# A change to a kernel

A Trainium2 kernel in raw Bass. Each change is traced through the code before it is run; then its result is given, and at the end why.

## The inputs

From the reference program:

~~~python
kernel_name = 'mk_gnn_preln_d1_gnn_r64_c80b62'
~~~

The reference program's inputs, by name, type and shape:

~~~text
x: float32 [50000, 128]
src: int32 [12500]
dst: int32 [12500]
edge_attr_3: float32 [12500, 3]
edge_attr_32: float32 [12500, 32]
edge_attr_5: float32 [12500, 5]
L0_gnn_w_rs: float32 [32, 128]
L0_gnn_w_rp: float32 [32, 128]
L0_gnn_w_rd: float32 [32, 128]
L0_gnn_w_pp: float32 [128, 256]
L0_gnn_w_pd: float32 [128, 256]
L0_gnn_res_w1: float32 [5, 128, 128]
L0_gnn_res_b1: float32 [5, 128]
L0_gnn_res_w2: float32 [5, 128, 128]
L0_gnn_res_b2: float32 [5, 128]
L0_gnn_res_wout: float32 [5, 128, 128]
~~~

## The kernel

This version passes the check below. Parts that the changes do not touch are left out, as marked.

~~~python
import concourse.bass as bass
from concourse import mybir
from contextlib import ExitStack
class Step:
    def __init__(self, i, c, unroll, total):
        if isinstance(i, int):
            i, c = 0, i * unroll + c
        self.i, self.c, self.unroll, self.total = i, c, unroll, total
        self.peeled = isinstance(i, int)
    def live(self, lag=0):
        return not self.peeled or 0 <= self.c - lag < self.total
    def has(self, lag):
        return not self.peeled or self.c - lag >= 0
    def n(self, lag=0):
        return self.i * self.unroll + (self.c - lag)
    def slot(self, lag=0):
        return (self.c - lag) % self.unroll
    def uses(self, lag=0):
# ... lines 19 to 31 left out
def load_group(eng, by_src, er, nxt, s, start, V, R, TB, done):
    def tiles(dram_rows):
        return dram_rows.rearrange("(t r) w -> r t w", r=R)
    P = er.shape[0]
    W = by_src.shape[1]
    eng.dma_start(er[V:P, s, :, 0:W], tiles(by_src[bass.ds(start + 1, TB * R), :])).then_inc(done, 16)
    eng.dma_start(er[0:V, s, :, 0:W], tiles(by_src[bass.ds(start, TB * R), :])[0].partition_broadcast(V)).then_inc(done, 16)
# ... lines 39 to 44 left out
def gnn_kernel(nc, x, src, dst, attr3, attr32, attr5, w_rs, w_rp, w_rd, w_pp, w_pd,
# ... lines 46 to 50 left out
    P = 128
    N, F = x.shape
    E = src.shape[0]
    NRBF, NP3, ND5, NMLP = attr32.shape[1], attr3.shape[1], attr5.shape[1], w1.shape[0]
    EPS = 1e-5
    TB = 4
    BLOCK = TB * P
# ... lines 58 to 68 stand in the diff
    G = -(-(-(-E // R)) // TB)
    ROWS = G * TB * R
    C_P, C_ONE, C_D, C_RBF = 0, V, 2 * V, 3 * V
    KT = C_RBF + NRBF
    W = 2 + KT
    SRC_ROWS = max(ROWS + 2, P * T + 1)
    PAD = N
    LOW = 256
    xb_view = lambda row, dram: dram[row, :].rearrange("(p t) f -> p t f", t=TB)
    ctx = ExitStack()
    with ctx:
# ... lines 80 to 83 left out
        by_low = nc.dram_tensor("edges_by_low", [P * T, W], fp32, kind="Internal").ap()
        by_src = nc.dram_tensor("edges_by_src", [SRC_ROWS, W], fp32, kind="Internal").ap()
        ysum = nc.dram_tensor("node_sums", [N + P, F], fp32, kind="Internal").ap()
        ident = sb("ident", [P, P])
        ident_h = sb("ident_h", [P, P], bf16)
        before_h = sb("before_h", [P, P], bf16)
        ones_h = sb("ones_h", [P, P], bf16)
        digits_h = sb("digits_h", [P, LOW], bf16)
        column = sb("column", [P, LOW])
        part = sb("part", [P, 1])
        trash = sb("trash", [P, 1])
        is_real = sb("is_real", [P, 1])
        neghalf = sb("neghalf", [P, TB])
        unit = sb("unit", [V, TB, KT])
        p_rows = sb("p_rows", [P, 1])
        d_rows = sb("d_rows", [P, 1])
        below = sb("below", [P, 1])
        w1_sb = sb("w1_sb", [P, NMLP, F])
        w2_sb = sb("w2_sb", [P, NMLP, F])
        wo_sb = sb("wo_sb", [P, NMLP, F])
# ... lines 104 to 108 left out
        zeros = sb("zeros", [P, 4 * F])
        psum = [ctx.enter_context(nc.psum_tensor(f"bank{i}", [P, 512], fp32)) for i in range(8)]
# ... lines 111 to 113 left out
        stats = sb("stats", [P, 4, TB, 6])
# ... lines 115 to 128 left out
        def psb(name, shape, dt=fp32):
            return own.enter_context(nc.sbuf_tensor(name, shape, dt))
        def psem(name):
            return own.enter_context(nc.semaphore(name))
        pay = psb("pay", [P, T, W])
        st_src = psb("st_src", [P, T], i32)
# ... lines 135 to 139 left out
        digit_f = psb("digit_f", [P, T])
        onehot = psb("onehot", [P, T, LOW], bf16)
        counts_h = psb("counts_h", [P, LOW], bf16)
        total = psb("total", [P, LOW])
        upto = psb("upto", [P, LOW])
        base = psb("base", [P, LOW])
        picked = psb("picked", [P, CH, LOW], bf16)
        rank_f = psb("rank_f", [P, T])
        rank_i = psb("rank_i", [P, T], i32)
# ... lines 149 to 154 stand in the diff
        rnorm = psb("rnorm", [P, 2, 4 * TB])
        nbias = psb("nbias", [P, 2, 4 * TB])
        padrow = psb("padrow", [P, 3, W])
        leadrow = psb("leadrow", [1, W])
        groups = []
        at = P * T + 1
# ... lines 161 to 167 left out
        def load_parts(dram, tile, eng, s, per):
            n = 0
            cut = FULL_P // 16 * 16
            flat = dram.rearrange("e c -> (e c)") if len(dram.shape) == 2 else dram
            for lo, hi, size in ((0, cut, T), (cut, FULL_P, T), (FULL_P, FULL_P + 1, REST)):
                if hi > lo and size:
                    first = lo * T * per
                    eng.dma_start(tile[lo:hi, 0:size * per],
                                  flat[first:first + (hi - lo) * size * per].rearrange("(p c) -> p c", p=hi - lo)).then_inc(s, 16)
                    n += 1
            return n
# ... lines 179 to 197 stand in the diff
            stored = [sem(f"n_stored{i}") for i in range(4)]
            st_done, ln_done, xc_done, nrm_v, nrm_a = (sem("n_" + s) for s in (
                "stats_done", "norm_steps_done", "centred", "rectified_by_vector", "rectified_by_scalar"))
            xT_done, s1_done, a_done, s2_done, b_done, s3_done, o_done, row_done = (sem("n_" + s) for s in (
                "xT_done", "s1_done", "a_done", "s2_done", "b_done", "s3_done", "o_done", "row_done"))
# ... lines 203 to 210 stand in the diff
            s_scan = psem("scan_steps")
            def at(b):
                return slice(N - BLOCK, N) if b == NB - 1 else slice(b * BLOCK, (b + 1) * BLOCK)
# ... lines 214 to 234 stand in the diff
                        c = ps.chunk(k, half)
                        if c is not None:
                            return ps, c, half
                return None
            with nc.Block() as block:
                @block.sync
                def _(sp):
# ... lines 242 to 248 stand in the diff
                        s = b % 4
                        sp.wait_ge(row_done, b + 1)
# ... lines 251 to 279 stand in the diff
                            sp.dma_start(wr_sb[C_RBF:KT, 1, :], w_rd).then_inc(s_w2, 16)
                            sp.dma_start(wr_sb[C_RBF:KT, 2, :], w_rs).then_inc(s_w2, 16)
                        if k == 10:
                            sp.dma_start(by_src[0:1, :], leadrow[:, :]).then_inc(s_init, 16)
                            for row, parts, each in groups:
                                sp.dma_start(by_src[row:row + parts * each, :].rearrange("(p t) w -> p t w", t=each),
                                             padrow[0:parts, 0:each, :]).then_inc(s_init, 16)
# ... lines 287 to 308 stand in the diff
                            t = c * CH + j
                            nc.gpsimd.indirect_dma_start(
                                out=ps.dram, out_offset=bass.IndirectOffsetOnAxis(ap=rank_i[:, t:t + 1], axis=0),
                                in_=pay[:, t, :], in_offset=None).then_inc(s_scat[j], 16)
                    nc.gpsimd.iota(column[:, :], [[1, LOW]], base=0, channel_multiplier=0,
                                   allow_small_or_imprecise_dtypes=True)
# ... lines 315 to 321 stand in the diff
                    nc.gpsimd.memset(st32[:, :, :], 0.0).then_inc(s_staged, 1)
                    nc.gpsimd.memset(ones_h[:, :], 1.0)
                    nc.gpsimd.memset(earlier[:, :, :], 0.0).then_inc(s_cst, 1)
                    pool.wait_ge(s_cst, 2)
# ... lines 326 to 331 left out
                    nc.gpsimd.memset(nxt[:, :, :], 0).then_inc(s_cst, 1)
                    pool.wait_ge(s_cst, 3)
                    nc.gpsimd.memset(padrow[:, :, 0:1].bitcast(i32), PAD)
                    nc.gpsimd.memset(leadrow[:, 0:1].bitcast(i32), PAD + 1).then_inc(s_cst, 1)
# ... lines 336 to 342 stand in the diff
                    nc.gpsimd.tensor_copy(pay[:, :, 2 + C_P:2 + C_P + NP3], st3[:, :, :])
                    nc.gpsimd.tensor_copy(pay[:, :, 2 + C_D:2 + C_D + ND5], st5[:, :, :])
                    nc.gpsimd.tensor_copy(pay[:, :, 2 + C_RBF:W], st32[:, :, :])
                    nc.gpsimd.memset(er[:, :, :, W:2 + P], 0.0).then_inc(s_pay, 1)
                    pool.wait_ge(s_pay, 2)
                    for c in range(CHUNKS):
                        scatter(passes[0], c)
# ... lines 350 to 356 stand in the diff
                        scatter(passes[1], c)
# ... lines 358 to 363 stand in the diff
                @block.vector
                def _(dve):
                    def stats(b, lo, hi):
                        s = b % NX
                        if lo == 0:
                            dve.wait_ge(x_in[s], 16 * (b // NX + 1))
                        for j in range(lo, hi):
                            last = nc.vector.bn_stats(stat[:, b % 16, j, :], xin[:, s, j, :])
                        if hi == TB:
                            last.then_inc(st_done, 1)
                    def ln_part(B, part):
# ... lines 375 to 382 left out
                        if part == 0:
                            dve.wait_ge(st_done, b + n)
                            V_.tensor_tensor(t[1], st[:, :, 1], st[:, :, 4], ALU.subtract).then_inc(ln_done, 1)
                            V_.tensor_tensor(t[0], st[:, :, 1], st[:, :, 4], ALU.add).then_inc(ln_done, 1)
                            V_.tensor_tensor(t[2], st[:, :, 2], st[:, :, 5], ALU.add).then_inc(ln_done, 1)
                        elif part == 1:
                            after(2)
                            V_.tensor_tensor(t[1], t[1], t[1], ALU.mult).then_inc(ln_done, 1)
                            V_.tensor_scalar(mean, t[0], 0.5, None, ALU.mult).then_inc(ln_done, 1)
                            after(4)
                            V_.scalar_tensor_tensor(out=t[1], in0=t[1], scalar=F / 4.0, in1=t[2], op0=ALU.mult, op1=ALU.add).then_inc(ln_done, 1)
                        elif part == 2:
                            after(6)
                            V_.tensor_scalar(t[2], t[1], 1.0 / F, EPS, ALU.mult, ALU.add).then_inc(ln_done, 1)
                            V_.tensor_scalar(t[3], t[1], -0.5 / F, -0.5 * EPS, ALU.mult, ALU.add).then_inc(ln_done, 1)
                            after(7)
                            V_.tensor_single_scalar(t[4].bitcast(i32), t[2].bitcast(i32), 1, op=ALU.arith_shift_right).then_inc(ln_done, 1)
                        elif part == 3:
                            after(9)
                            V_.tensor_scalar(t[5].bitcast(i32), t[4].bitcast(i32), -1.0, float(0x5f3759df), ALU.mult, ALU.add).then_inc(ln_done, 1)
                            after(10)
                            V_.tensor_tensor(t[0], t[5], t[5], ALU.mult).then_inc(ln_done, 1)
                        elif part == 4:
                            after(11)
                            V_.tensor_tensor(t[0], t[0], t[3], ALU.mult).then_inc(ln_done, 1)
                            after(12)
                            V_.scalar_tensor_tensor(out=t[5], in0=t[0], scalar=1.5, in1=t[5], op0=ALU.add, op1=ALU.mult).then_inc(ln_done, 1)
                        elif part == 5:
                            after(13)
                            V_.tensor_tensor(t[0], t[5], t[5], ALU.mult).then_inc(ln_done, 1)
                            after(14)
                            V_.tensor_tensor(t[0], t[0], t[3], ALU.mult).then_inc(ln_done, 1)
                        elif part == 6:
                            after(15)
                            V_.scalar_tensor_tensor(out=t[5], in0=t[0], scalar=1.5, in1=t[5], op0=ALU.add, op1=ALU.mult).then_inc(ln_done, 1)
                            after(16)
                            V_.tensor_tensor(t[0], t[5], t[5], ALU.mult).then_inc(ln_done, 1)
                            after(17)
                            V_.tensor_tensor(t[0], t[0], t[3], ALU.mult).then_inc(ln_done, 1)
                        elif part == 7:
                            after(18)
# ... lines 424 to 435 stand in the diff
                            if b >= 4:
                                dve.wait_ge(xT_done, b - 3)
# ... lines 438 to 447 stand in the diff
                    def digits(ps):
                        n = ps.n
                        if n == 0:
                            dve.wait_ge(s_src, 16 * N_SRC)
                            nc.vector.tensor_single_scalar(digit_i[:, :], st_src[:, :], LOW - 1, op=ALU.bitwise_and).then_inc(s_digit, 1)
                        else:
                            dve.wait_ge(s_back, 16)
                            nc.vector.tensor_single_scalar(digit_i[:, :], pay[:, :, 0].bitcast(i32), LOW.bit_length() - 1,
# ... lines 456 to 476 stand in the diff
                        dve.wait_ge(s_scan, 2 * ps.n + 1)
                        nc.vector.tensor_tensor_scan(upto[:, :], total[:, :], zeros[:, 0:LOW], 0.0, ALU.add, ALU.add).then_inc(s_scan, 1)
                        dve.wait_ge(s_scan, 2 * ps.n + 2)
                        nc.vector.tensor_tensor(base[:, :], upto[:, :], total[:, :], ALU.subtract).then_inc(s_base, 1)
                    def picks(ps, c, half):
                        n = ps.n
                        dve.wait_ge(s_run, n * CHUNKS + c + 1)
                        for j in ((0, 1, 2, 3), (4, 5, 6))[half]:
                            t = c * CH + j
# ... lines 486 to 491 stand in the diff
                            dve.wait_ge(s_corr, n + 1)
                            nc.vector.scalar_tensor_tensor(out=rank_i[:, cols], in0=rank_f[:, cols], scalar=float(n), in1=corr[:, cols],
                                                           op0=ALU.add, op1=ALU.add).then_inc(s_rank, 1)
                    n_chain = [0]
                    def link(ins):
                        n_chain[0] += 1
                        ins.then_inc(s_dve, 1)
# ... lines 499 to 559 stand in the diff
                        if b < NB and TB - by_scalar(b) <= j < TB:
                            B = batch_of(b)
                            q, i, s = B % 2, (b - batches[B][0]) * TB + j, b % NX
                            act.wait_ge(ln_done, (B + 1) * LN_OPS)
                            if b >= 4:
                                act.wait_ge(xT_done, b - 3)
                            ins = nc.scalar.activation(xn[:, b % 4, j, :], xin[:, s, j, :], ACT.Relu,
# ... lines 567 to 583 stand in the diff
                                act.wait_ge(s_w, 16 * 5)
# ... lines 585 to 591 stand in the diff
                                act.wait_ge(o_done, k - 4)
                            nc.scalar.activation(s3[:, (k - 2) % 3, :], BANK_X[(k - 2) % 4][:, :], ACT.Silu,
                                                 bias=b2_sb[:, m:m + 1]).then_inc(s3_done, 1)
                        if 0 <= k - 3 < NB:
# ... lines 596 to 599 left out
                            nc.scalar.copy(rowout[:, b % 4, :, :].rearrange("p t f -> p (t f)"), BANK_O[:, :]).then_inc(row_done, 1)
                @block.tensor
# ... lines 602 to 612 stand in the diff
                        nc.tensor.matmul(BANK_COUNT[:, 0:LOW], ones_h[:, :], counts_h[:, :], start=True, **start).then_inc(s_total, 1)
                        nc.tensor.matmul(BANK_RUN[:, 0:LOW], before_h[:, :], counts_h[:, :], start=True, **start)
                    def running(ps, c):
                        pe.wait_ge(s_pick, (ps.n * CHUNKS + c) * CH)
                        for t in range((c - 1) * CH, c * CH):
                            last = nc.tensor.matmul(BANK_RUN[:, 0:LOW], ident_h[:, :], onehot[:, t, :], start=False, **start)
                        last.then_inc(s_run, 1)
# ... lines 620 to 626 stand in the diff
                            for j in range(TB):
                                last = nc.tensor.matmul(BANK_X[k % 4][:, j * P:(j + 1) * P], xn[:, k % 4, j, :], ident[:, :],
                                                        start=j == 0, stop=False, is_transpose=True, skip_group_check=True)
                            last.then_inc(xT_done, 1)
                        for ps in passes:
                            if k == ps.chunks:
                                pe.wait_ge(s_base, ps.n + 1)
                                nc.tensor.matmul(BANK_RUN[:, 0:LOW], ident[:, :], base[:, :], start=False, **start).then_inc(s_run, 1)
                            elif ps.chunk(k):
                                running(ps, ps.chunk(k))
                        if 0 <= k - 1 < NB:
                            pe.wait_ge(s1_done, k)
                            if k == 1:
                                pe.wait_ge(s_w, 16 * 5)
                            if k >= 2:
                                pe.wait_ge(s2_done, k - 1)
# ... lines 643 to 651 stand in the diff
                        if 0 <= k - 2 < NB:
                            pe.wait_ge(s2_done, k - 1)
                            nc.tensor.matmul(BANK_X[(k - 2) % 4][:, :], w2_sb[:, m, :], s2[:, (k - 2) % 3, :], start=False, stop=True,
                                             skip_group_check=True).then_inc(b_done, 1)
                        if 0 <= k - 3 < NB:
# ... lines 657 to 673 left out
        def final_stage():
# ... lines 675 to 679 left out
            with ExitStack() as own:
# ... lines 681 to 690 left out
                with nc.Block() as block:
                    @block.sync
                    def _(sp):
                        def load_x(k, lag):
                            if k.live(lag):
                                s = k.slot(lag)
                                if k.has(lag + 4):
                                    sp.wait_ge(row_done, k.n(lag + 3))
                                    alone(sp, passed)
                                sp.dma_start(xin[:, s, :, :], xb_view(rows_of(k)(lag), x)).then_inc(x_in[s], 16)
# ... lines 701 to 716 left out
                    def _(dve):
                        def body(k):
                            if k.live(3):
# ... lines 720 to 724 left out
                                nc.vector.tensor_tensor(rowout[:, q, :, :].rearrange("p t f -> p (t f)"), BANK_O[:, :],
                                                        xin[:, q, :, :].rearrange("p t f -> p (t f)"), ALU.add).then_inc(row_done, 1)
                        steps(dve, body)
                    @block.scalar
                    def _(act):
                        def silu1(k):
                            if k.live():
# ... lines 732 to 735 left out
                                nc.scalar.activation(s1[:, s, :], BANK_X[s][:, :], ACT.Silu).then_inc(s1_done, 1)
                        def silu2(k):
                            if k.live(1):
# ... lines 739 to 742 left out
                                nc.scalar.activation(s2[:, s, :], BANK_A[:, :], ACT.Silu, bias=b1_sb[:, m:m + 1]).then_inc(s2_done, 1)
                        def silu3(k):
                            if k.live(2):
# ... lines 746 to 749 left out
                                nc.scalar.activation(s3[:, s, :], BANK_X[s][:, :], ACT.Silu, bias=b2_sb[:, m:m + 1]).then_inc(s3_done, 1)
# ... lines 751 to 766 left out
                    def _(pe):
                        def body(k):
# ... lines 769 to 777 left out
                            if k.live(1):
# ... lines 779 to 782 left out
                                nc.tensor.matmul(BANK_A[:, :], w1_sb[:, m, :], s1[:, s, :], start=True, stop=True).then_inc(a_done, 1)
# ... lines 784 to 802 left out
def edge_phase(nc, env):
# ... lines 804 to 806 left out
    P, F, TB, V, R, G, KT, W, BLOCK, EPS = (env[n] for n in ("P", "F", "TB", "V", "R", "G", "KT", "W", "BLOCK", "EPS"))
    x, by_src, ysum, psum, sb = (env[n] for n in ("x", "by_src", "ysum", "psum", "sb"))
    ident, unit, trash, is_real, neghalf, zeros = (
        env[n] for n in ("ident", "unit", "trash", "is_real", "neghalf", "zeros"))
    w1_sb, w2_sb, wo_sb, b1_sb, b2_sb, wr_sb, wpp_sb, wpd_sb = (
# ... lines 812 to 814 left out
    xg, xn, stats, mv, ve, rstd, s1, s2, s3, urow = (
# ... lines 816 to 819 left out
    C_P, C_RBF, p_rows, d_rows = (env[n] for n in ("C_P", "C_RBF", "p_rows", "d_rows"))
# ... lines 821 to 839 left out
    with ExitStack() as own:
# ... lines 841 to 855 left out
        def nm(k, lag, m, plus=0):
# ... lines 857 to 863 left out
        with nc.Block() as block:
# ... lines 865 to 884 left out
            def _(pool):
                def carry_rows(k, lag):
# ... lines 887 to 891 left out
                    nc.gpsimd.tensor_copy(er[0:V, s, :, 2:W], unit[:, :, :]).then_inc(unit_done, 1)
# ... lines 893 to 901 left out
                def scale(k, lag):
                    if k.live(lag):
# ... lines 904 to 906 left out
                        nc.gpsimd.tensor_scalar(ve[:, s, :], mv[:, s, :, 1], EPS, None, ALU.add).then_inc(ve_done, 1)
                        pool.wait_ge(ve_done, k.n(lag - 1))
                        nc.gpsimd.tensor_tensor(rstd[:, s, :], ve[:, s, :], neghalf[:, :], ALU.pow).then_inc(rstd_done, 1)
                def add_row(k, j):
                    if previous(k, j):
# ... lines 912 to 916 left out
                        nc.gpsimd.indirect_dma_start(
                            out=ysum, out_offset=bass.IndirectOffsetOnAxis(ap=row_i[:, s, b:b + 1], axis=0),
                            in_=urow[:, b, 0, :], in_offset=None, compute_op=ALU.add).then_inc(added[b], 16)
                def all_sums(k, j):
                    if k.live(1):
# ... lines 922 to 925 left out
                        nc.gpsimd.tensor_tensor(allsum[:, j % 2, 0, :], prod[:, j % 2, 0, :], prod[:, j % 2, 1, :], ALU.add).then_inc(sum1_done, 1)
                        pool.wait_ge(sum1_done, nt(k, j, 1))
                        pool.wait_ge(ms_done, nt(k, j, 1))
                        nc.gpsimd.tensor_tensor(allsum[:, j % 2, 1, :], allsum[:, j % 2, 0, :], msg[:, s, j, :], ALU.add).then_inc(sum_done, 1)
# ... lines 930 to 949 left out
            def _(dve):
                def indices(k, lag):
# ... lines 952 to 963 left out
                    nc.vector.tensor_scalar(row_f[:, s, :], srcf[:, s, :], trash[:, 0:1], is_real[:, 0:1], ALU.subtract, ALU.mult).then_inc(idx_a, 1)
                    dve.wait_ge(idx_a, n)
                    nc.vector.tensor_tensor(nxtf[:, s, :], row_f[:, s, :], ends[:, s, :], ALU.mult).then_inc(idx_b, 1)
                    dve.wait_ge(idx_b, n)
                    nc.vector.tensor_scalar(row_i[:, s, :], nxtf[:, s, :], trash[:, 0:1], None, ALU.add).then_inc(row_done, 1)
# ... lines 969 to 990 left out
                def residual(k, m):
                    if k.live():
# ... lines 993 to 995 left out
                        nc.vector.scalar_tensor_tensor(out=h2[:, m, :], in0=BANK_B[:, :], scalar=b2_sb[:, MLP[m]:MLP[m] + 1],
                                                       in1=hT[:, k.slot(), :], op0=ALU.add, op1=ALU.add).then_inc(h2_done, 1)
# ... lines 998 to 1039 left out
                def rectify(k, lag):
                    if k.live(lag):
                        dve.wait_ge(xT_done, k.n(lag - 1))
                        if k.has(lag + U):
                            dve.wait_ge(s1_done, k.n(lag + U - 1))
                        nc.vector.tensor_scalar_max(hT[:, k.slot(lag), :], HT_AT_G[:, :], 0.0).then_inc(hT_done, 1)
# ... lines 1046 to 1299 left out
~~~

## The check

Each version is built for the chip and then run in the instruction-level simulator with its race detector on. The run must end, and the outputs must be finite and agree with the reference within bounds. A version can fail by a data race, a semaphore race, a deadlock, NaN or inf, wrong values, a read of memory that it has not written, or a refusal by the build. The simulator fills memory that was never written with NaN and refuses most reads of bytes that still belong to an earlier tile.

## Change 1, to the kernel above

~~~diff
--- before.py
+++ after.py
@@ -58,11 +58,12 @@
     NB = -(-N // BLOCK)
     NX = 14
     CH = 7
+    OH = 14
     T = -(-E // P)
     CHUNKS = T // CH
     assert CHUNKS * CH == T
     FULL_P = E // T
-    assert T <= 256 and T < 9 * 11
+    assert T <= 256 and T % OH == 0
     REST = E - FULL_P * T
     V = 5
     R = P - V
@@ -149,6 +150,7 @@
         equal = psb("equal", [P, CHUNKS, CH, CH])
         earlier = psb("earlier", [P, CH, CH])
         corr = psb("corr", [P, T])
+        warm = psb("warm", [P, 1])
         stat = psb("stat", [P, 16, TB, 6])
         lnt = psb("lnt", [P, 2, 6, 4 * TB])
         means = psb("means", [P, 2, 4 * TB])
@@ -179,19 +181,21 @@
         N_SRC = 3
         N_REST = 12
         class Pass:
-            def __init__(self, n, digits, bases, chunks, dram):
-                self.n, self.digits, self.onehots, self.bases, self.chunks, self.dram = n, digits, digits + 1, bases, chunks, dram
+            def __init__(self, n, onehots, bases, chunks, dram):
+                self.n, self.onehots, self.bases, self.chunks, self.dram = n, onehots, bases, chunks, dram
             def made(self, k):
                 g = k - self.onehots
-                return range(9 * g, min(9 * g + 9, T)) if g >= 0 else range(0)
+                return range(OH * g, OH * (g + 1)) if 0 <= g < T // OH else range(0)
             def chunk(self, k, lag=0):
-                c = k - lag - self.chunks
-                return c // 2 if c >= 0 and c % 2 == 0 and c // 2 < CHUNKS else None
+                for c in range(CHUNKS):
+                    if self.chunks + 5 * c // 2 + lag == k:
+                        return c
+                return None
         def first_stage():
             m = 0
             BANK_X = (psum[0], psum[1], psum[2], psum[6])
             BANK_A, BANK_COUNT, BANK_RUN, BANK_O = psum[3], psum[4], psum[5], psum[7]
-            passes = (Pass(0, 5, 18, 20, by_low), Pass(1, 53, 66, 68, by_src))
+            passes = (Pass(0, 0, 8, 10, by_low), Pass(1, 50, 58, 60, by_src))
             LN_OPS = 20
             batches = [(0, 2), (2, 2)] + [(b, min(4, NB - b)) for b in range(4, NB, 4)]
             x_in = [sem(f"n_x_in{i}") for i in range(NX)]
@@ -203,8 +207,8 @@
             s_w, s_w2, s_cst, s_staged, s_src, s_edges, s_pay, s_init, s_back, s_dve = (psem(s) for s in (
                 "weights_in", "edge_weights_in", "constants_made", "stages_cleared", "src_in", "edges_in",
                 "payload_made", "tables_initialised", "sorted_by_low_in", "constants_derived"))
-            s_dig, s_corr, oh_v, oh_p, s_count, s_counts, s_total, s_base, s_run, s_pick, s_rank = (psem(s) for s in (
-                "digits_made", "corrections_made", "onehots_by_vector", "onehots_by_pool", "counts_done", "counts_read", "totals_done",
+            s_dig, s_corr, s_oh, s_count, s_counts, s_total, s_base, s_run, s_pick, s_rank = (psem(s) for s in (
+                "digits_made", "corrections_made", "onehots_made", "counts_done", "counts_read", "totals_done",
                 "bases_made", "running_counts", "ranks_picked", "rank_indices_made"))
             s_scat = [psem(f"scattered{i}") for i in range(CH)]
             s_digit = psem("digit_steps")
@@ -214,21 +218,24 @@
             def batch_of(b):
                 return next(i for i, (s, n) in enumerate(batches) if s <= b < s + n)
             def stats_at(k):
-                blocks = (2 * k + 4, 2 * k + 5) if 0 <= k < 6 else (k + 10,)
+                blocks = (2 * k + 2, 2 * k + 3) if k < 5 else (k + 7,)
                 return [b for b in blocks if b < NB]
             def parts_at(k):
-                if k == 1:
+                if k == 0:
+                    return [(1, p) for p in range(8)]
+                if k == 2:
                     return [(2, p) for p in range(8)]
-                if k in (4, 5):
-                    return [(3, p) for p in range(4 * (k - 4), 4 * (k - 3))]
                 todo = []
-                for B in range(4, len(batches)):
-                    p = k - (batches[B][0] - 6)
-                    if 0 <= p < 4:
-                        todo += [(B, 2 * p), (B, 2 * p + 1)]
+                for B in range(3, len(batches)):
+                    p = k - (batches[B][0] - 3)
+                    if p in (0, 1):
+                        todo += [(B, 4 * p + i) for i in range(4)]
                 return todo
             def by_scalar(b):
-                return 2
+                k = max(b - 1, 0)
+                return TB if any(ps.onehots <= k <= ps.onehots + T // OH for ps in passes) else TB // 2
+            def by_vector(n):
+                return sum(by_scalar(b) < TB for b in range(n))
             def picks_at(k):
                 for ps in passes:
                     for half in (0, 1):
@@ -242,7 +249,8 @@
                     def load_x(b):
                         s = b % NX
                         if b >= NX:
-                            sp.wait_ge(nrm_v, b - NX + 1)
+                            if by_vector(b - NX + 1):
+                                sp.wait_ge(nrm_v, by_vector(b - NX + 1))
                             sp.wait_ge(nrm_a, b - NX + 1)
                         sp.dma_start(xin[:, s, :, :], xb_view(at(b), x)).then_inc(x_in[s], 16)
                     def store(b):
@@ -251,29 +259,34 @@
                         if b == NB - 1:
                             sp.wait_ge(stored[(b - 1) % 4], 16 * ((b - 1) // 4 + 1))
                         sp.dma_start(xb_view(at(b), ysum), rowout[:, s, :, :]).then_inc(stored[s], 16)
-                    for b in range(2):
-                        load_x(b)
-                    sp.dma_start(w1_sb[:, :, :], w1.rearrange("m k n -> k m n")).then_inc(s_w, 16)
+                    load_x(0)
+                    load_x(1)
+                    sp.wait_ge(s_staged, 1)
+                    assert load_parts(src, st_src[:, :], sp, s_src, 1) == N_SRC
+                    sp.dma_start(w1_sb[:, m, :], w1[m, :, :]).then_inc(s_w, 16)
                     with nc.allow_non_contiguous_dma(reason="biases to partitions"):
                         sp.dma_start(b1_sb[:, :], b1.rearrange("m k -> k m"), allow_slow_non_contiguous=True).then_inc(s_w, 16)
                         sp.dma_start(b2_sb[:, :], b2.rearrange("m k -> k m"), allow_slow_non_contiguous=True).then_inc(s_w, 16)
-                    sp.dma_start(w2_sb[:, :, :], w2.rearrange("m k n -> k m n")).then_inc(s_w, 16)
-                    sp.dma_start(wo_sb[:, :, :], wout.rearrange("m k n -> k m n")).then_inc(s_w, 16)
-                    for b in range(2, 6):
+                    load_x(2)
+                    load_x(3)
+                    sp.dma_start(w2_sb[:, m, :], w2[m, :, :]).then_inc(s_w, 16)
+                    sp.dma_start(wo_sb[:, m, :], wout[m, :, :]).then_inc(s_w, 16)
+                    for b in range(4, 8):
                         load_x(b)
-                    sp.wait_ge(s_staged, 1)
-                    n_src = load_parts(src, st_src[:, :], sp, s_src, 1)
-                    assert n_src == N_SRC
+                    sp.wait_ge(s_staged, 2)
                     n_rest = 0
                     for dram, tile, per in ((dst, st_dst, 1), (attr3, st3, NP3), (attr5, st5, ND5), (attr32, st32, NRBF)):
                         flat = tile[:, :] if per == 1 else tile[:, :, :].rearrange("p t c -> p (t c)")
                         n_rest += load_parts(dram, flat, sp, s_edges, per)
                     assert n_rest == N_REST
-                    for b in range(6, NX):
+                    for b in range(8, NX):
                         load_x(b)
-                    for k in range(NB + 4):
+                    for k in range(2, NB + 4):
                         if k == 6:
                             sp.wait_ge(s_cst, 4)
+                            sp.dma_start(w1_sb[:, m + 1:, :], w1[m + 1:, :, :].rearrange("m k n -> k m n")).then_inc(s_w2, 16)
+                            sp.dma_start(w2_sb[:, m + 1:, :], w2[m + 1:, :, :].rearrange("m k n -> k m n")).then_inc(s_w2, 16)
+                            sp.dma_start(wo_sb[:, m + 1:, :], wout[m + 1:, :, :].rearrange("m k n -> k m n")).then_inc(s_w2, 16)
                             sp.dma_start(wpp_sb[:, :], w_pp).then_inc(s_w2, 16)
                             sp.dma_start(wpd_sb[:, :], w_pd).then_inc(s_w2, 16)
                             sp.dma_start(wr_sb[C_RBF:KT, 0, :], w_rp).then_inc(s_w2, 16)
@@ -287,22 +300,16 @@
                             sp.dma_start(ysum[N:N + P, :], zeros[:, 0:F]).then_inc(s_init, 16)
                         if 0 <= k - 4 < NB:
                             store(k - 4)
-                        if NX <= k + 11 < NB:
-                            load_x(k + 11)
+                        if NX <= k + 12 < NB:
+                            load_x(k + 12)
                     for s in s_scat:
                         sp.wait_ge(s, 2 * 16 * CHUNKS)
                     sp.wait_ge(s_init, 16 * (2 + len(groups)))
                     with nc.allow_non_contiguous_dma(reason="one word of each row"):
                         load_group(sp, by_src, er, nxt, 0, 0, V, R, TB, rows_in[0])
-                    sp.wait_ge(s_w2, 16 * 5)
+                    sp.wait_ge(s_w2, 16 * 8)
                 @block.gpsimd
                 def _(pool):
-                    def onehots(ps):
-                        pool.wait_ge(s_dig, ps.n + 1)
-                        for k in range(ps.onehots, ps.onehots + 11):
-                            for t in list(ps.made(k))[3:]:
-                                last = nc.gpsimd.tensor_scalar(onehot[:, t, :], digits_h[:, :], digit_f[:, t:t + 1], None, ALU.is_equal)
-                            last.then_inc(oh_p, 1)
                     def scatter(ps, c):
                         pool.wait_ge(s_rank, ps.n * CHUNKS + c + 1)
                         for j in range(CH):
@@ -315,7 +322,7 @@
                     nc.gpsimd.iota(part[:, :], [[0, 1]], base=0, channel_multiplier=1,
                                    allow_small_or_imprecise_dtypes=True)
                     nc.gpsimd.memset(zeros[:, :], 0.0).then_inc(s_cst, 1)
-                    nc.gpsimd.memset(st_src[:, :], PAD)
+                    nc.gpsimd.memset(st_src[:, :], PAD).then_inc(s_staged, 1)
                     nc.gpsimd.memset(st_dst[:, :], 0)
                     nc.gpsimd.memset(st3[:, :, :], 0.0)
                     nc.gpsimd.memset(st5[:, :, :], 0.0)
@@ -336,7 +343,6 @@
                     nc.gpsimd.memset(pay[:, :, 2:2 + C_RBF], 0.0).then_inc(s_pay, 1)
                     pool.wait_ge(s_pay, 1)
                     nc.gpsimd.memset(pay[:, :, 2 + C_ONE:3 + C_ONE], 1.0)
-                    onehots(passes[0])
                     pool.wait_ge(s_edges, 16 * N_REST)
                     nc.gpsimd.tensor_copy(pay[:, :, 0:1].bitcast(i32), st_src[:, :].unsqueeze(2))
                     nc.gpsimd.tensor_copy(pay[:, :, 1:2].bitcast(i32), st_dst[:, :].unsqueeze(2))
@@ -350,7 +356,6 @@
                     for s in s_scat:
                         pool.wait_ge(s, 16 * CHUNKS)
                     nc.gpsimd.dma_start(pay[:, :, :], by_low.rearrange("(p t) w -> p t w", t=T)).then_inc(s_back, 16)
-                    onehots(passes[1])
                     pool.wait_ge(s_back, 16)
                     pool.wait_ge(s_init, 16 * (2 + len(groups)))
                     for c in range(CHUNKS):
@@ -358,6 +363,7 @@
                     for s in s_scat:
                         pool.wait_ge(s, 2 * 16 * CHUNKS)
                     pool.wait_ge(rows_in[0], 48)
+                    pool.wait_ge(s_dve, 4)
                     nc.gpsimd.tensor_copy(er[0:V, 0, :, 2:W], unit[:, :, :]).then_inc(unit_done, 1)
                     for j in range(TB):
                         gather_tile(nc.gpsimd, x, yin, er, 0, j, gathered[0])
@@ -424,12 +430,13 @@
                             if B >= 2:
                                 last = batches[B - 2][0] + batches[B - 2][1]
                                 dve.wait_ge(nrm_a, last)
-                                dve.wait_ge(nrm_v, last)
+                                if by_vector(last):
+                                    dve.wait_ge(nrm_v, by_vector(last))
                             V_.scalar_tensor_tensor(out=r, in0=t[0], scalar=1.5, in1=t[5], op0=ALU.add, op1=ALU.mult).then_inc(ln_done, 1)
                             after(19)
                             V_.scalar_tensor_tensor(out=nb, in0=mean, scalar=-1.0, in1=r, op0=ALU.mult, op1=ALU.mult).then_inc(ln_done, 1)
                     def centre(b):
-                        if b < NB:
+                        if b < NB and by_scalar(b) < TB:
                             B = batch_of(b)
                             q, i, s, d = B % 2, (b - batches[B][0]) * TB, b % NX, TB - by_scalar(b)
                             dve.wait_ge(ln_done, (B + 1) * LN_OPS)
@@ -438,10 +445,10 @@
                             nc.vector.tensor_tensor(xn[:, b % 4, 0:d, :], xin[:, s, 0:d, :],
                                                     means[:, q, i:i + d].unsqueeze(2).to_broadcast([P, d, F]), ALU.subtract).then_inc(xc_done, 1)
                     def rectify(b):
-                        if b < NB:
+                        if b < NB and by_scalar(b) < TB:
                             B = batch_of(b)
                             q, i, d = B % 2, (b - batches[B][0]) * TB, TB - by_scalar(b)
-                            dve.wait_ge(xc_done, b + 1)
+                            dve.wait_ge(xc_done, by_vector(b + 1))
                             nc.vector.scalar_tensor_tensor(out=xn[:, b % 4, 0:d, :], in0=xn[:, b % 4, 0:d, :], scalar=0.0,
                                                            in1=rnorm[:, q, i:i + d].unsqueeze(2).to_broadcast([P, d, F]),
                                                            op0=ALU.max, op1=ALU.mult).then_inc(nrm_v, 1)
@@ -456,21 +463,22 @@
                                                            op=ALU.arith_shift_right).then_inc(s_digit, 1)
                         dve.wait_ge(s_digit, 3 * n + 1)
                         nc.vector.tensor_copy(digit_f[:, :], digit_i[:, :]).then_inc(s_dig, 1)
+                        dve.wait_ge(s_dig, n + 1)
                     def corrections(ps):
                         n = ps.n
                         d = digit_f[:, :].rearrange("p (c j) -> p c j", j=CH)
-                        dve.wait_ge(s_dig, n + 1)
                         nc.vector.tensor_tensor(equal[:, :, :, :], d.unsqueeze(3).to_broadcast([P, CHUNKS, CH, CH]),
                                                 d.unsqueeze(2).to_broadcast([P, CHUNKS, CH, CH]), ALU.is_equal).then_inc(s_digit, 1)
                         dve.wait_ge(s_digit, 3 * n + 2)
+                        dve.wait_ge(s_cst, 3)
                         nc.vector.tensor_tensor(equal[:, :, :, :], equal[:, :, :, :],
                                                 earlier[:, :, :].unsqueeze(1).to_broadcast([P, CHUNKS, CH, CH]), ALU.mult).then_inc(s_digit, 1)
                         dve.wait_ge(s_digit, 3 * n + 3)
                         nc.vector.tensor_reduce(corr[:, :], equal[:, :, :, :].rearrange("p c j i -> p (c j) i"), AX.X, ALU.add).then_inc(s_corr, 1)
                     def onehots(ps, k):
-                        for t in list(ps.made(k))[:3]:
+                        for t in ps.made(k):
                             last = nc.vector.tensor_scalar(onehot[:, t, :], digits_h[:, :], digit_f[:, t:t + 1], None, ALU.is_equal)
-                        last.then_inc(oh_v, 1)
+                        last.then_inc(s_oh, 1)
                     def totals(ps):
                         dve.wait_ge(s_total, ps.n + 1)
                         nc.vector.tensor_copy(total[:, :], BANK_COUNT[:, 0:LOW]).then_inc(s_scan, 1)
@@ -486,6 +494,8 @@
                             nc.vector.scalar_tensor_tensor(
                                 out=picked[:, j, :], in0=BANK_RUN[:, 0:LOW], scalar=1.0, in1=onehot[:, t, :],
                                 op0=ALU.mult, op1=ALU.mult, accum_out=rank_f[:, t:t + 1]).then_inc(s_pick, 1)
+                    def ranks(ps, c, half):
+                        n = ps.n
                         if half == 1:
                             cols = slice(c * CH, (c + 1) * CH)
                             dve.wait_ge(s_pick, (n * CHUNKS + c + 1) * CH)
@@ -499,61 +509,59 @@
                         dve.wait_ge(s_dve, n_chain[0])
                     dve.wait_ge(s_cst, 1)
                     link(nc.vector.tensor_scalar(ident[:, :], column[:, 0:P], part[:, 0:1], None, ALU.is_equal))
+                    nc.vector.tensor_copy(digits_h[:, :], column[:, :])
+                    nc.vector.tensor_scalar(ident_h[:, :], column[:, 0:P], part[:, 0:1], None, ALU.is_equal)
+                    nc.vector.tensor_scalar(before_h[:, :], column[:, 0:P], part[:, 0:1], None, ALU.is_gt).then_inc(s_dve, 1)
                     for b in (0, 1):
                         stats(b, 0, TB)
                     for part_ in range(8):
                         ln_part(0, part_)
-                    for b in (0, 1):
-                        centre(b)
-                        rectify(b)
-                    for b in (2, 3):
-                        stats(b, 0, TB)
-                    for part_ in range(8):
-                        ln_part(1, part_)
-                    nc.vector.tensor_copy(digits_h[:, :], column[:, :])
-                    nc.vector.tensor_scalar(ident_h[:, :], column[:, 0:P], part[:, 0:1], None, ALU.is_equal)
-                    nc.vector.tensor_scalar(before_h[:, :], column[:, 0:P], part[:, 0:1], None, ALU.is_gt)
-                    nc.vector.tensor_scalar(trash[:, :], part[:, :], float(N), None, ALU.add)
-                    nc.vector.tensor_scalar(is_real[:, :], part[:, :], float(V), None, ALU.is_ge)
-                    nc.vector.tensor_scalar(p_rows[:, :], part[:, :], float(C_P + V), None, ALU.is_lt)
-                    nc.vector.tensor_scalar(below[:, :], part[:, :], float(C_D + V), None, ALU.is_lt)
-                    link(nc.vector.memset(unit[:, :, :], 0.0))
-                    nc.vector.tensor_scalar(d_rows[:, :], part[:, :], float(C_D), below[:, 0:1], ALU.is_ge, ALU.mult)
-                    for t in range(TB):
-                        nc.vector.memset(unit[:, t, C_ONE:C_ONE + 1], 1.0)
-                        nc.vector.tensor_copy(unit[:, t, C_P:C_P + NP3], ident[0:V, 0:NP3])
-                        last = nc.vector.tensor_copy(unit[:, t, C_D:C_D + ND5], ident[0:V, 0:ND5])
-                    last.then_inc(s_dve, 1)
+                    digits(passes[0])
                     for k in range(NB):
                         blocks, todo = stats_at(k), parts_at(k)
-                        early = len(blocks) == 2
-                        centre(k + 2)
-                        if not early:
-                            for B, p in todo[:1]:
-                                ln_part(B, p)
+                        centre(k + 1)
                         for b in blocks[:1]:
-                            stats(b, 0, 2)
-                        rectify(k + 2)
-                        for b in blocks[:1]:
-                            stats(b, 2, TB)
+                            stats(b, 0, TB)
+                        rectify(k + 1)
                         for b in blocks[1:]:
                             stats(b, 0, TB)
-                        for B, p in todo if early else todo[1:]:
+                        for B, p in todo[:1]:
+                            ln_part(B, p)
+                        pick = picks_at(k)
+                        if pick:
+                            picks(*pick)
+                        for B, p in todo[1:2]:
                             ln_part(B, p)
                         for ps in passes:
-                            if k == ps.digits:
+                            if k == ps.onehots and ps.n:
                                 digits(ps)
                             if len(ps.made(k)):
                                 onehots(ps, k)
-                            if k == ps.onehots + 11:
+                            if k == ps.onehots + T // OH:
                                 corrections(ps)
                             if k == ps.bases:
                                 dve.wait_ge(s_count, ps.n + 1)
                                 nc.vector.tensor_copy(counts_h[:, :], BANK_COUNT[:, 0:LOW]).then_inc(s_counts, 1)
                             if k == ps.bases + 1:
                                 totals(ps)
-                        if picks_at(k):
-                            picks(*picks_at(k))
+                        for B, p in todo[2:]:
+                            ln_part(B, p)
+                        if pick:
+                            ranks(*pick)
+                        if k == 9:
+                            nc.vector.tensor_scalar(trash[:, :], part[:, :], float(N), None, ALU.add)
+                            nc.vector.tensor_scalar(is_real[:, :], part[:, :], float(V), None, ALU.is_ge)
+                            nc.vector.tensor_scalar(p_rows[:, :], part[:, :], float(C_P + V), None, ALU.is_lt)
+                            nc.vector.tensor_scalar(below[:, :], part[:, :], float(C_D + V), None, ALU.is_lt)
+                            nc.vector.memset(unit[:, :, :], 0.0).then_inc(s_dve, 1)
+                        if k == 11:
+                            dve.wait_ge(s_dve, 3)
+                            nc.vector.tensor_scalar(d_rows[:, :], part[:, :], float(C_D), below[:, 0:1], ALU.is_ge, ALU.mult)
+                            for t in range(TB):
+                                nc.vector.memset(unit[:, t, C_ONE:C_ONE + 1], 1.0)
+                                nc.vector.tensor_copy(unit[:, t, C_P:C_P + NP3], ident[0:V, 0:NP3])
+                                last = nc.vector.tensor_copy(unit[:, t, C_D:C_D + ND5], ident[0:V, 0:ND5])
+                            last.then_inc(s_dve, 1)
                 @block.scalar
                 def _(act):
                     def norm(b, j):
@@ -567,17 +575,19 @@
                                                        bias=nbias[:, q, i:i + 1], scale=rnorm[:, q, i:i + 1])
                             if j == TB - 1:
                                 ins.then_inc(nrm_a, 1)
-                    for b in (0, 1):
-                        for j in range(TB):
-                            norm(b, j)
+                    act.wait_ge(s_cst, 1)
+                    nc.scalar.activation(warm[:, :], zeros[:, 0:1], ACT.Silu)
+                    for j in range(TB):
+                        norm(0, j)
                     for k in range(NB + 3):
                         if k < NB:
                             act.wait_ge(xT_done, k + 1)
                             if k >= 3:
                                 act.wait_ge(a_done, k - 2)
                             nc.scalar.activation(s1[:, k % 3, :], BANK_X[k % 4][:, :], ACT.Silu).then_inc(s1_done, 1)
-                        norm(k + 2, 1)
-                        norm(k + 2, 2)
+                        norm(k + 1, 0)
+                        norm(k + 1, 1)
+                        norm(k + 1, 2)
                         if 0 <= k - 1 < NB:
                             act.wait_ge(a_done, k)
                             if k == 1:
@@ -585,7 +595,7 @@
                             if k >= 4:
                                 act.wait_ge(b_done, k - 3)
                             nc.scalar.activation(s2[:, (k - 1) % 3, :], BANK_A[:, :], ACT.Silu, bias=b1_sb[:, m:m + 1]).then_inc(s2_done, 1)
-                        norm(k + 2, 3)
+                        norm(k + 1, 3)
                         if 0 <= k - 2 < NB:
                             act.wait_ge(b_done, k - 1)
                             if k >= 5:
@@ -602,11 +612,10 @@
                 def _(pe):
                     start = dict(stop=True, skip_group_check=True)
                     def counts(ps, g):
-                        pe.wait_ge(oh_v, ps.n * 11 + g + 1)
-                        pe.wait_ge(oh_p, ps.n * 11 + g + 1)
+                        pe.wait_ge(s_oh, ps.n * (T // OH) + g + 1)
                         for t in ps.made(ps.onehots + g):
                             last = nc.tensor.matmul(BANK_COUNT[:, 0:LOW], ident_h[:, :], onehot[:, t, :], start=t == 0, **start)
-                        if g == 10:
+                        if g == T // OH - 1:
                             last.then_inc(s_count, 1)
                     def seeds(ps):
                         pe.wait_ge(s_counts, ps.n + 1)
@@ -620,7 +629,8 @@
                     pe.wait_ge(s_dve, 1)
                     for k in range(NB + 3):
                         if k < NB:
-                            pe.wait_ge(nrm_v, k + 1)
+                            if by_scalar(k) < TB:
+                                pe.wait_ge(nrm_v, by_vector(k + 1))
                             pe.wait_ge(nrm_a, k + 1)
                             if k >= 4:
                                 pe.wait_ge(s3_done, k - 3)
@@ -643,9 +653,9 @@
                             nc.tensor.matmul(BANK_A[:, :], w1_sb[:, m, :], s1[:, (k - 1) % 3, :], start=True, stop=True).then_inc(a_done, 1)
                         for ps in passes:
                             g = k - 1 - ps.onehots
-                            if 0 <= g < 11:
+                            if 0 <= g < T // OH:
                                 if ps.n == 0 and g == 0:
-                                    pe.wait_ge(s_dve, 3)
+                                    pe.wait_ge(s_dve, 2)
                                 counts(ps, g)
                             if k == ps.bases:
                                 seeds(ps)
~~~

### Trace

1. Hunks in order.
 - Constants: `OH = 14` and an assertion `T % OH == 0`. New tile `warm` [P,1].
 - `Pass` drops `digits` and has groups of 14. `chunk` steps by `5*c//2`, and the passes start at (0, 8, 10) and (50, 58, 60).
 - Semaphores `oh_v` and `oh_p` become `s_oh`.
 - `stats_at`, `parts_at` and `by_scalar` are rescheduled, with a new `by_vector`.
 - Sync: guarded `nrm_v` wait, src loads moved early, weights split between `s_w` and `s_w2` (8), `load_x(k + 12)`.
 - Pool: `onehots` and both its calls removed, `s_staged` incremented twice, wait `s_dve` 4 added.
 - Vector: all one-hots here, picks and ranks split, constants moved to k = 9 and 11.
 - Scalar: warm-up, norm one block ahead. Tensor: new counts.

2. Size of T. The old `assert ... T < 9 * 11` and `CHUNKS * CH == T` give a multiple of 7 below 99. The old Pool group 10 took `range(90, T)[3:]`, which has an element only for T of at least 94, hence 98. Then 98 % 14 = 0, there are 7 groups and CHUNKS = 14. 98 is the value that fits both old engines having work in group 10.

3. `by_scalar` and the rectify counts. Pass 0 has onehots 0, so k 0..7 gives TB for blocks 0..8. Pass 1 gives TB for blocks 51..58. Does the tensor queue wait for a count that never comes? `by_vector(9)` = 0 and the wait is skipped. Block 9 has by_scalar 2, and the wait is `by_vector(10)` = 1, matching the first `nrm_v` increment. `xc_done` uses `by_vector(b + 1)`, the same count. For a TB block, scalar `norm` covers j = 0..3 and increments `nrm_a` at j = 3. Closed.

4. Layer-norm schedule. At k = 0 the statistics of blocks 2 and 3 precede batch 1. At k = 2 blocks 6 and 7 precede batch 2, which needs `st_done` 8. Batch 3 (start 8) runs at k = 5 and 6; statistics reached block 11 at k = 4. Batch start 12 begins at k = 9 and needs block 15, done at k = 8. `centre(S)` comes at k = S-1, after part 7 at S-2. Part 7 at k = 2 waits for `nrm_a` 2, supplied by scalar's `norm(1)` in its trip 0. No cycle.

5. Ring of `xin`. The loop from k = 2 loads block 14 first and waits for `nrm_a` 1; then block 15, and so on, so no block is skipped. Could the load overwrite xin while `bn_stats` still reads it? Scalar's normalisation waited for `ln_done`, which follows `st_done`; `nrm_a` therefore covers the statistics. Closed.

6. Counting pass on the tensor queue. Group g is made at vector trip g and counted at tensor trip g+1, with `s_oh` at n*7+g+1: first 1, last of pass 0 is 7, last of pass 1 is 14. Group 6 increments `s_count` at trip 7. Vector reads the bank at k = 8, seeds run at tensor trip 8, totals at k = 9, base at tensor trip 10. Picks for c = 0 fall at k = 10 and 11, c = 1 at 12 and 13, c = 2 at 15 and 16, c = 13 at 42 and 43; none coincide. Pass 1 begins at 50, so `onehot` is rewritten after picks of chunk 13 waited for `s_run`. Closed.

7. Constants. `s_dve` counts: ident 1, before_h 2, memset of unit 3 (k = 9), last copy 4 (k = 11). The tensor queue waits for 1 and 2, Pool for 4 before reading `unit`. `earlier` is read after the new `dve.wait_ge(s_cst, 3)`. `digit_f` is read by one-hots after the moved `dve.wait_ge(s_dig, n + 1)`. `warm` reads `zeros` after `s_cst` 1, which the memset of zeros increments. These close.

8. Weights. Five `s_w` transfers remain: w1, b1, b2, w2 and wo at index m. The later slices add three to the five edge weights; `sp.wait_ge(s_w2, 16 * 8)` agrees.

9. `s_staged`. The memset of `st_src` brings it to 1 and that of `st32` to 2; Sync waits for 1 before the src loads and for 2 before the rest. One engine increments, so no ambiguity.

10. Waits that left with Pool's `onehots`. Its first line was `pool.wait_ge(s_dig, ps.n + 1)`. For pass 0, `s_dig` is incremented by vector after `dve.wait_ge(s_src, 16 * N_SRC)`, so Pool inherited the arrival of the three src loads. Directly after the removed call Pool runs `pool.wait_ge(s_edges, 16 * N_REST)` and then `nc.gpsimd.tensor_copy(pay[:, :, 0:1].bitcast(i32), st_src[:, :].unsqueeze(2))`. Which wait now covers `st_src`? `s_edges` counts dst, attr3, attr5 and attr32 only; the src loads increment `s_src`. Pool's other waits before this point, `s_cst` 2 and 3 and `s_pay` 1, are met by its own instructions.

11. Could `s_edges` imply `s_src`? Both groups leave from Sync, src earlier. The Trainium skill's DMA page says that completion is not FIFO per issuing engine and that only the earlier transfer's own semaphore proves its bytes landed. The kernel itself waits on `stored` before an overlapping last store from the same queue. Sync does not wait for `s_src` between the groups. Lines 326 to 331 are left out; they stand among the constant memsets, and nothing printed there mentions `s_src`.

12. Is there a later closing line? `scatter` waits for `s_rank`, which follows vector's digits, but the copy into `pay` precedes it. So the write of `st_src` by DMA and Pool's read are unordered. In simulated time src would probably land much earlier, so values could be right; the race detector looks at ordering.

13. The pass 1 removal of `onehots(passes[1])` on Pool is harmless: `pool.wait_ge(s_back, 16)` follows.

14. The schedule, counts and new operands hold. The one fault found is the lost ordering between the src loads and Pool's copy of `st_src`, present on every schedule as a missing edge. The forecast is a data race on `st_src` in SBUF.

Verdict before the run: it fails with a data race (chance of passing: 14 in 100).

### Result

The version passed the check. It also gave the right result on a Trainium2 chip.

## Why change 1 passed

A near version failed with a data race:

~~~text
RaceCondition: Single-core race (core 0)
READ(earlier) without proper synchronization with prior op WRITE(earlier) which is Pool instruction #15, but this READ is only synchronized with Pool instructions through #13.
Prior Instruction I-563 :  PL Memset out=[dt.float32@earlier_set:[[49, 128], [1, 49]]] mode=Const constant=0  update:S[constants_made]++1
Current Instruction I-1572 : DVE TensorTensor wait:S[digit_steps]>=2 out=[dt.float32@equal_set:[[686, 128], [1, 686]]] in=[dt.float32@equal_set:[[686, 128], [1, 686]], dt.float32@earlier_set:[[49, 128], [0, 14], [1, 49]]] op=AluOpType.mult  update:S[digit_steps]++1
~~~

From that version to this one:

~~~diff
--- before.py
+++ after.py
@@ -471,4 +471,5 @@
                                                 d.unsqueeze(2).to_broadcast([P, CHUNKS, CH, CH]), ALU.is_equal).then_inc(s_digit, 1)
                         dve.wait_ge(s_digit, 3 * n + 2)
+                        dve.wait_ge(s_cst, 3)
                         nc.vector.tensor_tensor(equal[:, :, :, :], equal[:, :, :, :],
                                                 earlier[:, :, :].unsqueeze(1).to_broadcast([P, CHUNKS, CH, CH]), ALU.mult).then_inc(s_digit, 1)
~~~

The removed Pool `onehots` took paths of order with it, among them one for each of these two.

**`earlier`:** The message blames the DVE read of `earlier`, ordered only through Pool #13, against the memset, #15. Counting back over `ones_h`, #13 is the `st32` memset, whose `s_staged` likely reached DVE through Sync and an x load. In the kernel before the change, `oh_p` protected the read: Tensor waited for it, and DVE followed through `xT_done`. This version adds `dve.wait_ge(s_cst, 3)`. The increments are `zeros` 1, `earlier` 2, `nxt` 3, so the wait covers the memset. This rule comes from the message and the code.

**`st_src`:** Pool copies it after waiting only for `s_edges` at `16 * N_REST`. By the Trainium skill's DMA page, each engine's semaphore increment lands after every earlier write from that engine, across its queues, and k is the largest number up to 16 dividing both slowest dims. `N_REST` = 12 means all three parts of `load_parts` are issued for each tensor. The part `(0, cut, T)` has a multiple of 16 partitions, so its later loads use all 16 engines, and the full count proves the earlier src writes landed. That the detector accepts it by this same rule is likely, not shown.

The trace in hindsight. Step 11 went wrong, and steps 12 and 14 built on it. It said "only the earlier transfer's own semaphore proves its bytes landed". The DMA page says less: a later k = 1 transfer proves nothing about fifteen engines. The same passage makes the increment strongly ordered after every earlier write of its engine. The engine count of the later loads was never worked out, although `cut = FULL_P // 16 * 16` prints it: 16 engines, all waited for in full. Step 12's claim that the DMA write and Pool's read are "unordered" is therefore false.

Step 7 quoted the line that mattered, `dve.wait_ge(s_cst, 3)`, but gave it one sentence, without the `s_cst` count or the `oh_p` path that had ordered `earlier`. T = 98 in step 2 is confirmed by the message: 686 elements are 14 chunks of 49.

To carry over. When work moves off an engine, list the data its waits and increments ordered for others, as `oh_p` did for `earlier`. Before calling an earlier HWDGE load unordered on trn2, compute whether a later, fully awaited DMA from the same queue uses every engine that the earlier load used.
